# A change to a kernel

A Trainium2 kernel in raw Bass. Each change is traced through the code before it is run; then its result is given, and at the end why.

## The inputs

The reference program's inputs, by name, type and shape:

~~~text
x: float32 [625, 512]
src: int32 [10000]
dst: int32 [10000]
edge_attr_64: float32 [10000, 64]
edge_weight: float32 [10000]
node_vec1: float32 [625, 1]
L0_gnn_W_e: float32 [8, 512, 64]
L0_gnn_W_r: float32 [8, 512, 64]
L0_gnn_a: float32 [8, 320]
L0_ffn_w_gate: float32 [1408, 512]
L0_ffn_w_up: float32 [1408, 512]
L0_ffn_w_down: float32 [512, 1408]
L1_gnn_Wm: float32 [512, 256]
L1_gnn_bm: float32 [256]
L1_gnn_W1: float32 [512, 128]
L1_gnn_b1: float32 [128]
L1_gnn_gamma: float32 [128]
L1_gnn_beta: float32 [128]
L1_gnn_W2: float32 [128, 512]
L1_gnn_b2: float32 [512]
L1_ffn_gate_w: float32 [512, 8]
L1_ffn_W1: float32 [8, 512, 64]
L1_ffn_W2: float32 [8, 64, 512]
L1_ffn_W3: float32 [8, 512, 64]
L2_gnn_Ws: float32 [3, 576, 512]
L2_gnn_bs: float32 [3, 512]
L2_gnn_gammas: float32 [3, 512]
L2_gnn_betas: float32 [3, 512]
L2_ffn_Wg: float32 [512, 8]
L2_ffn_W1: float32 [8, 512, 64]
L2_ffn_b1: float32 [8, 64]
L2_ffn_W2: float32 [8, 64, 512]
L2_ffn_b2: float32 [8, 512]
L3_gnn_f_w1: float32 [64, 16]
L3_gnn_f_b1: float32 [16]
L3_gnn_f_w2: float32 [16, 16]
L3_gnn_f_b2: float32 [16]
L3_gnn_s1_w: float32 [4, 16, 512]
L3_gnn_s1_b: float32 [4, 512]
L3_gnn_b1_w: float32 [4, 16, 512]
L3_gnn_b1_b: float32 [4, 512]
L3_gnn_wq: float32 [4, 512, 512]
L3_gnn_bq: float32 [4, 512]
L3_gnn_wk: float32 [4, 512, 512]
L3_gnn_bk: float32 [4, 512]
L3_gnn_wv: float32 [4, 512, 512]
L3_gnn_bv: float32 [4, 512]
L3_gnn_wo: float32 [4, 512, 512]
L3_gnn_bo: float32 [4, 512]
L3_gnn_s2_w: float32 [4, 16, 512]
L3_gnn_s2_b: float32 [4, 512]
L3_gnn_b2_w: float32 [4, 16, 512]
L3_gnn_b2_b: float32 [4, 512]
L3_gnn_m_w1: float32 [4, 512, 512]
L3_gnn_m_b1: float32 [4, 512]
L3_gnn_m_w2: float32 [4, 512, 512]
L3_gnn_m_b2: float32 [4, 512]
L3_ffn_gate_w: float32 [8, 512]
L3_ffn_biases: float32 [8]
L3_ffn_w1: float32 [8, 512, 1024]
L3_ffn_w3: float32 [8, 512, 1024]
L3_ffn_w2: float32 [8, 1024, 512]
L3_ffn_sw1: float32 [512, 1024]
L3_ffn_sw3: float32 [512, 1024]
L3_ffn_sw2: float32 [1024, 512]
~~~

## The kernel

This version passes the check below. Parts that the changes do not touch are left out, as marked.

~~~python
from contextlib import ExitStack, contextmanager
import numpy as np
import concourse.bass as bass
from concourse import mybir
F32, F32R, BF16, I16, I32, U32 = (mybir.dt.float32, mybir.dt.float32r, mybir.dt.bfloat16,
                                  mybir.dt.int16, mybir.dt.int32, mybir.dt.uint32)
ALU, ACT, AX = mybir.AluOpType, mybir.ActivationFunctionType, mybir.AxisListType
N, E, D = 625, 10000, 512
P, NT = 125, 5
ET = E // P
GROUPS = ET // 4
CHUNKS = GROUPS // 2
PAIR_ROWS = 128 * 3053
K4 = D // 128
HEADS0, DH0 = 8, 64
# ... lines 16 to 19 left out
BANK = 512
# ... lines 21 to 23 left out
MARKS = ET // STEPS
# ... lines 25 to 41 left out
class Tally:
    def __init__(self, engine):
        self.engine, self.count, self.turn, self.per, self.base = engine, {}, None, {}, {}
    def add(self, sem, n=1):
        self.count[sem.name] = self.count.get(sem.name, 0) + n
        return self.now(sem)
    def now(self, sem):
        c = self.count.get(sem.name, 0)
        if self.turn is None:
            return c
        return self.turn * self.per.get(sem.name, 0) + c
# ... lines 53 to 55 left out
        self.turn, self.per, before = turn, per, dict(self.count)
# ... lines 57 to 63 left out
SLOT_LOADS = (0, 2, 6, 11, SLOTS_X)
# ... lines 65 to 81 left out
def groups_of(u):
    return ([(j, c, WIDTHS[u]) for j in range(2) for c in range(K4)]
            + [(2, c, D) for c in range(WIDTHS[u] // 128)])
# ... lines 85 to 115 left out
def bcast(row, at, n, parts):
    return row[bass.ds(at, n)].partition_broadcast(parts)
class Slot:
    def __init__(self, ap, filled, taken):
        self.ap, self.filled, self.taken = ap, filled, taken
class Slots:
    def __init__(self, slots, tally):
        self.slots, self.tally, self.turn = slots, tally, {"T": 0, "W": 0, "N": 0}
    def next(self, kind):
        s = self.slots[kind][self.turn[kind] % 2]
        self.turn[kind] += 1
        first = self.tally.turn is None and self.tally.count.get(s.filled.name, 0) == 0
        before = None if first else self.tally.now(s.filled)
        return s, self.tally.add(s.filled), before
    def skip(self, **kinds):
        for kind, n in kinds.items():
            for _ in range(n):
                self.next(kind)
    def align(self):
        self.turn = {"T": 0, "W": 0, "N": 0}
def program(nc, a, out, loops):
    ctx = ExitStack()
    def sb(name, shape, dt=F32):
        return ctx.enter_context(nc.sbuf_tensor(name, shape, dt))
    def passing(name, shape, dt=F32):
        with nc.sbuf_tensor(name, shape, dt) as t:
            return t
    def sem(name):
        return ctx.enter_context(nc.semaphore(name))
# ... lines 145 to 148 left out
    y_slots = nc.dram_tensor("y_slots", [ROWS_A_SLOT * SLOTS_X, D], F32, kind="Internal").ap()
# ... lines 150 to 156 stand in the diff
        CNT = CNT_ROWS[0:P, :, :]
        MASK_FLAT = sb("MASK", [P, NT * N + 1], BF16)
        MASK = MASK_FLAT[:, 0:NT * N].rearrange("p (a b) -> p a b", a=NT)
        CWP = MASK_FLAT[:, 0:4 * ET].rearrange("p (e c) -> p e c", c=4)
        G_ROWS = sb("G", [128, NT, N])
        G = G_ROWS[0:P, :, :]
# ... lines 163 to 168 stand in the diff
        PC = sb("PC", [128, 3 * K4 * BLOCKS])
# ... lines 170 to 172 left out
        ONES = sb("ONES", [128, 128])
# ... lines 174 to 188 left out
        SIDX = sb("SIDX", [128, ET], U32)
        FS_ROWS = sb("FS", [128, 9 * ET])
        FS = FS_ROWS[0:P, :].rearrange("p (r e) -> p r e", r=9)
# ... lines 192 to 204 stand in the diff
        WG = sb("WG", [128, 3, K4, 8])
        BI = sb("BI", [P, 8])
# ... lines 207 to 218 stand in the diff
            MODR = passing("MODR", [128, 2, D], F32R)
        ctx.enter_context(nc.sbuf_tensor("AR_rest", [128, PR_ + R_END], F32))
        def view(at, parts, *shape, dt=F32):
            n = 1
            for s in shape:
                n *= s
            words = n if dt in (F32, I32, U32) else (n + 1) // 2
            v = AR[0:parts, at:at + words]
            if dt != F32:
                v = v.bitcast(dt)[:, 0:n]
            if len(shape) == 1:
                return v
            names = "abc"[:len(shape)]
            return v.rearrange(f"p ({' '.join(names)}) -> p {' '.join(names)}",
                               **{k: s for k, s in zip(names[1:], shape[1:])})
# ... lines 234 to 241 left out
        HOT = [HOT0, HOT1]
# ... lines 243 to 250 left out
        Z = [WR[0:P, 0, 1, D * b:D * (b + 1)] for b in range(4)]
# ... lines 252 to 257 left out
        FIRST = WR[:, 0, 0, :]
        ERR = [FIRST[0:P, 256 * b:256 * (b + 1)].rearrange("p (a b) -> p a b", a=4) for b in range(2)]
        S1 = [FIRST[0:P, 512 + 256 * b:512 + 256 * (b + 1)].bitcast(BF16).rearrange(
            "p (a b) -> p a b", a=4) for b in range(PARTS)]
# ... lines 262 to 268 stand in the diff
        XGT = [MODW[:, b, :].rearrange("p (c n) -> p c n", c=K4) for b in range(2)]
        HTX = [MODW[:, 2 + b, :].rearrange("p (c n) -> p c n", c=K4) for b in range(2)]
        YO = [BR[:, b, :] for b in range(2)]
# ... lines 272 to 279 left out
        SEAT = FS_ROWS[0:P, 456:456 + 2 * NT]
# ... lines 281 to 290 stand in the diff
        ROW = [view(PT_ + 1250 + 512 * b, P, D) for b in range(2)]
        MF = view(KT_, P, NT, 256)
        HB = view(V_, P, NT, 128)
        HBT = view(V_ + 640, 128, N)
        GE = [[view(PT_ + 1250 + 512 * (2 * b + i), P, D) for i in range(2)] for b in range(2)]
        EMB = view(PT_, 64, N)
        EMN = view(PT_ + 625, 64, N)
        EMR = view(PT_ + 1250, 64, N)
        ZC = view(PT_ + 1875, 16, N)
# ... lines 300 to 308 stand in the diff
            return WR[:, s, j, :].rearrange("p (c n) -> p c n", c=K4)[:, :, 0:n]
        PS = ctx.enter_context(nc.psum_tensor("PS", [128, 8 * BANK], F32))
        slots = {}
        for kind, at, size in (("T", 0, BANK), ("W", 2 * BANK, 2 * BANK), ("N", 6 * BANK, BANK)):
# ... lines 313 to 319 stand in the diff
        loaded = [sem("weights_in_0"), sem("weights_in_1")]
# ... lines 321 to 327 left out
        uv_ready, hr_split = sem("uv_ready"), sem("hr_split")
        ids_in = [sem(f"edge_ids_in_{b}") for b in range(2)]
        apart_ready, from_ready, hot_built = sem("apart_ready"), sem("from_ready"), sem("hot_built")
        diff_filled, diff_taken, score_ready = sem("diff_filled"), sem("diff_taken"), sem("score_ready")
        weighed_ready = sem("weighed_ready")
        scattered = sem("scores_scattered")
# ... lines 334 to 338 left out
        graph_filled, graph_taken = sem("graph_filled"), sem("graph_taken")
# ... lines 340 to 346 stand in the diff
        bent_ready, slope_ready, bend_ready = sem("bent_ready"), sem("slope_ready"), sem("bend_ready")
# ... lines 348 to 350 left out
        weights_summed, prob_ready = sem("weights_summed"), sem("prob_ready")
        relu_ready = sem("relu_ready")
        last_prob_ready, bias_added = sem("last_prob_ready"), sem("bias_added")
        absw_ready, kept_ready, quant_ready = sem("absw_ready"), sem("kept_ready"), sem("quant_ready")
# ... lines 355 to 381 left out
        def loads(sp):
# ... lines 383 to 388 left out
            def load(mats):
                k = batch[0]
                batch[0] += 1
                if k >= 2:
                    sp.wait_ge(weights_used, k - 1)
                for dst, src in mats:
                    sp.dma_start(dst, src).then_inc(loaded[k % 2], 16)
                    landed[k % 2] += 16
            def mat(s, j, name, at=None):
                src = a[name] if at is None else a[name][at]
                return WR[:, s, j, :], src
# ... lines 400 to 410 left out
            for b in range(2):
                sp.dma_start(pair_sums[b].rearrange("(p q) c -> p (q c)", p=128)
                             .rearrange("p (a q) -> p a q", a=2),
                             FLAT[1].unsqueeze(1).broadcast_to([128, 2, 3053])).then_inc(sums_cleared, 16)
            edge_ids(0)
            edge_ids(1)
            sp.dma_start(pair_scores.rearrange("(p q) h -> p (q h)", p=128)
                         .rearrange("p (a q) -> p a q", a=8),
                         FLAT[0].unsqueeze(1).broadcast_to([128, 8, 3053])).then_inc(scores_cleared, 16)
            load([mat(1, 0, "gate", 0), mat(1, 1, "up", 0), mat(1, 2, "down", 0)])
            sp.wait_ge(hr_split, NT)
# ... lines 422 to 424 left out
            for g in range(4, GROUPS + 1):
                if g < GROUPS:
                    sp.wait_ge(edge_read, g - 3)
                    edge_rows(g)
                j = (g - 1) // 2
# ... lines 430 to 459 stand in the diff
                  (WR[:, 0, 2, 0:D], a["W2"])])
            load([mat(1, j, x) for j, x in enumerate(("e_W1", "e_W3", "e_W2"))])
            load([mat(0, j, "Wtop", j) for j in range(3)])
            load([(WR[0:64, 1, 0, 0:3 * D], a["Wbot"]), (WR[64:128, 1, 0, 0:3 * D], a["Wbot"]),
# ... lines 464 to 471 left out
            def mlp_rows(i):
# ... lines 473 to 475 left out
                sp.dma_start(BR[0:P, 2, :], bcast(a["brow"], i * 3 * D + 2 * D, D, P)).then_inc(br2_in, 16)
            sp.dma_start(EMN, bcast(a["noise"], 0, N, 64)).then_inc(noise_in, 16)
# ... lines 478 to 520 left out
            def slot_rows(b):
                lo, hi = SLOT_LOADS[b], SLOT_LOADS[b + 1]
# ... lines 523 to 538 left out
        def _(sp):
# ... lines 540 to 545 left out
        def _(pe):
            n = Tally("pe")
            psum = Slots(slots, n)
            mm = nc.tensor.matmul
            def fill(kind):
                s, _, before = psum.next(kind)
                if before is not None:
                    pe.wait_ge(s.taken, before)
                return s
# ... lines 555 to 568 left out
            def tile(t):
                return slice(P * t, P * (t + 1))
            def turn_y(ready):
                for t in range(NT):
                    s = fill("T")
                    if ready is not None:
                        pe.wait_ge(ready, n.add(ready))
                    for c in range(K4):
                        last = nc.tensor.transpose(s.ap[:, P * c:P * (c + 1)],
                                                   Y[0:P, t, 128 * c:128 * (c + 1)], ID[0:P, 0:P])
                    last.then_inc(s.filled, 1)
                all_taken("T")
            def transpose_y():
                turn_y(y_ready)
            def all_taken(kinds):
                for kind in kinds:
                    for s in slots[kind]:
                        pe.wait_ge(s.taken, n.now(s.filled))
# ... lines 587 to 641 left out
            pe.wait_ge(uv_ready, 1)
# ... lines 643 to 648 left out
            s = fill("W")
# ... lines 650 to 662 stand in the diff
                    mm(PS[0:128, at:at + size], ZB[:, 0:128], ZB[:, 0:size], start=True,
# ... lines 664 to 669 left out
            def difference(m):
                g, j = divmod(m, 4)
                if j == 0:
                    pe.wait_ge(hot_built, NT * (g + 1))
# ... lines 674 to 682 stand in the diff
# ... lines 683 to 692 left out
            pe.wait_ge(hr_split, NT)
            for m in range(ET + 4):
                if m == 4:
                    zero(ea)
                if m < ET:
                    difference(m)
                if m >= 4:
# ... lines 700 to 723 stand in the diff
            def turn_head(k):
                pe.wait_ge(weights_summed, k + 1)
                if k:
                    pe.wait_ge(heads_taken, k)
                for c in range(NT):
                    last = nc.tensor.transpose(TURNED[:, c, 0:P], SP0[k % 4][:, tile(c)], ID[0:P, 0:P])
# ... lines 730 to 735 stand in the diff
            for k in range(HEADS_ALL):
# ... lines 737 to 742 stand in the diff
                    o = fill("N")
# ... lines 744 to 753 left out
            pe.wait_ge(raw_taken, HEADS_ALL)
            pe.wait_ge(heads_taken, HEADS_ALL)
# ... lines 756 to 950 left out
            def gate(k):
# ... lines 952 to 960 left out
            def up(k):
# ... lines 962 to 975 left out
            def down(k):
# ... lines 977 to 979 left out
                n, rows = sum_of(k), rows_of(k)
# ... lines 981 to 995 left out
            def ranks():
# ... lines 997 to 999 left out
                at = 7 * BANK
# ... lines 1001 to 1029 left out
        def _(act):
# ... lines 1031 to 1033 left out
            def take(kind):
                s, k, _ = psum.next(kind)
                act.wait_ge(s.filled, k)
                return s
            def tile(t):
                return slice(P * t, P * (t + 1))
            for rows, name in ((SRC_ROWS, "src_p"), (DST_ROWS, "dst_p"), (WEIGHT_ROWS, "edge_weight")):
# ... lines 1041 to 1048 stand in the diff
                   .then_inc(small_in, 16)
            act.dma_start(BI[:, :], bcast(a["biases"], 0, 8, P)).then_inc(small_in, 16)
# ... lines 1051 to 1060 left out
            s, k, _ = psum.next("N")
            act.wait_ge(s.taken, k)
            fn(EXP_ROWS, WEIGHT_ROWS, ACT.Exp, bias=SM[0:ET, 3:4]).then_inc(exp_ready, 1)
            n.add(exp_ready)
            psum.skip(N=2)
# ... lines 1066 to 1087 stand in the diff
                    act.wait_ge(ids_in[g // 2 % 2], 32 * (g // 4 + 1))
                if q >= 4:
                    act.wait_ge(from_ready, q - 3)
                fn(APART[q % 4], IDB[g // 2 % 2][0:P, 0, 500 * (g % 2):500 * (g % 2 + 1)], ACT.Abs,
                   bias=NODE[:, 1, k:k + 1]).then_inc(apart_ready, 1)
            def from_hot(q):
                act.wait_ge(apart_ready, q + 1)
                if q >= 4:
                    act.wait_ge(hot_built, q - 3)
                fn(FROM[q % 4], APART[q % 4], ACT.Relu, bias=1.0, scale=-1.0).then_inc(from_ready, 1)
            def magnitude(m):
                if not 0 <= m < ET:
                    return
                act.wait_ge(diff_filled, m + 1)
                if m >= 4:
                    act.wait_ge(score_ready, m - 3)
                fn(Z[m % 4], DIFF[m % 4], ACT.Abs).then_inc(diff_taken, 1)
# ... lines 1105 to 1107 left out
            for g in range(GROUPS):
                b = g % 2
                m = 4 * (g - 1)
                for k in range(NT):
# ... lines 1112 to 1115 left out
                    if k == 0:
# ... lines 1117 to 1119 left out
                        fn(S1[g % PARTS][:, :, 0:64], ER[g % 4], ACT.Copy).then_inc(high_ready, 1)
                    if k == 2:
                        act.wait_ge(edge_read, g + 1)
                        fn(S1[g % PARTS][:, :, 64:128], ERR[b], ACT.Copy).then_inc(middle_ready, 1)
                    if k == 4:
                        act.wait_ge(last_ready, g + 1)
                        fn(S2[g % PARTS][:, :, 0:64], ERR[b], ACT.Copy).then_inc(low_ready, 1)
                    if k in (1, 3, 4):
                        magnitude(m + (1, 3, 4).index(k))
# ... lines 1129 to 1134 stand in the diff
            done = [0]
            def quantized(u, late=False):
                def magnitudes(k):
                    j, c, width = groups[k]
# ... lines 1139 to 1146 stand in the diff
                for k, (j, c, width) in enumerate(groups):
                    if late:
                        yield
# ... lines 1150 to 1156 stand in the diff
                    if k == len(groups) - 1:
                        done[0] += len(groups)
# ... lines 1159 to 1195 stand in the diff
                if k + 3 < HEADS_ALL:
# ... lines 1197 to 1207 stand in the diff
                pass
            psum.skip(N=NT)
            for s in slots["N"]:
                act.wait_ge(s.filled, n.now(s.filled))
            psum.align()
            def ffn_unit(chunks=K4, scaled=False, between=lambda: None):
# ... lines 1214 to 1222 left out
                if scaled:
                    for t in range(NT):
                        s = take("T")
                        fn(CT8[:, tile(t)], s.ap[0:8, 0:P], ACT.Copy).then_inc(s.taken, 1)
# ... lines 1227 to 1247 left out
            for t in range(NT):
                s, k, _ = psum.next("N")
# ... lines 1250 to 1265 left out
            for t in range(NT):
                s, k, _ = psum.next("N")
# ... lines 1268 to 1292 left out
            with act.Fori(0, BLOCKS) as i, n.loop(i, BLOCKS, loops, "block"):
# ... lines 1294 to 1297 left out
                for h in range(HEADS3):
                    psum.skip(W=1)
                    s = take("W")
                    fn(KT[:, h, :], s.ap[:, 0:N], ACT.Identity,
                       bias=PC[:, bass.ds(i * 12 + 4 + h, 1)]).then_inc(s.taken, 1)
# ... lines 1303 to 1329 left out
                for m in range(K4):
                    s = take("W")
                    fn(HT[:, m, :], s.ap[:, 0:N], ACT.Relu,
                       bias=PC[:, bass.ds(i * 12 + 8 + m, 1)]).then_inc(s.taken, 1)
# ... lines 1334 to 1371 left out
        def _(pool):
# ... lines 1373 to 1401 left out
            def put_scores(m):
                pool.wait_ge(score_ready, m + 1)
# ... lines 1404 to 1415 left out
            def signed(u):
# ... lines 1417 to 1434 stand in the diff
                    inverse_roots([t - 1])
                if k % 3 == 2 and k >= 5:
                    next(ahead, None)
# ... lines 1438 to 1502 left out
        def _(dve):
# ... lines 1504 to 1506 left out
            def take(kind):
                s, k, _ = psum.next(kind)
                dve.wait_ge(s.filled, k)
                return s
            def step(ins):
                ins.then_inc(vector_step, 1)
                dve.wait_ge(vector_step, n.add(vector_step))
# ... lines 1514 to 1519 left out
            def tile(t):
                return slice(P * t, P * (t + 1))
# ... lines 1522 to 1585 left out
            def mark(i):
# ... lines 1587 to 1595 left out
                at = slice(MARKS * i, MARKS * (i + 1))
# ... lines 1597 to 1599 left out
            def total(i):
                at = slice(MARKS * i, MARKS * (i + 1))
# ... lines 1602 to 1604 left out
                v.tensor_scalar(CW[0:P, at, 0], found[:, :, 0], 1.0, None, ALU.add).then_inc(s.taken, 1)
                dve.wait_ge(s.taken, n.now(s.filled))
                v.tensor_tensor(CW[0:P, at, 1], FS[:, 5, at], FS[:, 0, at], ALU.add).then_inc(totals_ready, 1)
            for i in range(STEPS):
# ... lines 1609 to 1612 left out
                    continue
# ... lines 1614 to 1626 stand in the diff
                                     AX.X, ALU.add))
# ... lines 1628 to 1630 left out
            v.tensor_tensor(UV[:, :, 0:8], part[0], part[1], ALU.subtract).then_inc(uv_ready, 1)
# ... lines 1632 to 1635 left out
            v.tensor_tensor(REST, s.ap[0:96, 0:N], VROW[:, :], ALU.subtract).then_inc(s.taken, 1)
            dve.wait_ge(s.taken, n.now(s.filled))
            v.tensor_copy(VROW[32:64, :], REST[32:64, :])
# ... lines 1639 to 1645 stand in the diff
                    dve.wait_ge(ids_in[g // 2 % 2], 32 * (g // 4 + 1))
                dve.wait_ge(from_ready, q + 1)
                v.scalar_tensor_tensor(
                    HOT[g % 2][0:P, k, :], IDB[g // 2 % 2][0:P, 1, 500 * (g % 2):500 * (g % 2 + 1)],
# ... lines 1650 to 1656 stand in the diff
                    dve.wait_ge(scattered, 16 * (m - SCORES_AHEAD + 1))
                v.tensor_reduce(TS[0:P, m % SCORES_AHEAD, :], Z[m % 4].rearrange("p (h d) -> p h d", d=DH0),
                                AX.X, ALU.add).then_inc(score_ready, 1)
# ... lines 1660 to 1687 left out
            dve.wait_ge(apart_ready, 1)
# ... lines 1689 to 1694 stand in the diff
                high_rest(g)
# ... lines 1696 to 1703 left out
# ... lines 1704 to 1725 stand in the diff
            def raw_scores(k):
                t, h = divmod(k, HEADS0)
                if h == 0:
                    dve.wait_ge(pairs_in[t % 2], 32 * (t // 2 + 1))
# ... lines 1730 to 1736 stand in the diff
            def shift(k):
                t, h = divmod(k, HEADS0)
                z = SH[:, t % 2, h, :]
                dve.wait_ge(raw_taken, k + 1)
# ... lines 1741 to 1744 left out
            def weighted(k):
                t, h = divmod(k, HEADS0)
                z = SP0[k % 4]
                dve.wait_ge(bend_ready, k + 1)
                dve.wait_ge(counted_ready, k + 1)
                v.tensor_tensor_reduce(out=z, in0=z, in1=BENT[k % 4], scale=1.0, scalar=0.0,
                                       op0=ALU.mult, op1=ALU.add, accum_out=HM[:, t % 2, 2, h:h + 1])\
                 .then_inc(weights_summed, 1)
            def add_heads(t):
                den = HM[:, t % 2, 3, :]
                dve.wait_ge(weights_summed, HEADS0 * (t + 1))
# ... lines 1756 to 1762 left out
                dve.wait_ge(s.taken, n.now(s.filled))
                step(v.tensor_tensor(X[0:P, t, :], X[0:P, t, :], y, ALU.add))
                stats(t, X[0:P, t, :])
# ... lines 1766 to 1771 stand in the diff
            weighted(0)
# ... lines 1773 to 1778 stand in the diff
                    weighted(k + 2)
                if k + 4 < NT * HEADS0:
# ... lines 1781 to 1787 stand in the diff
# ... lines 1788 to 1790 left out
            def ffn_unit(chunks=K4, scaled=None, scalar=None, after=None, between=lambda: None):
                for m in range(chunks):
                    s, k, _ = psum.next("W")
# ... lines 1794 to 1801 left out
                if scaled:
                    dve.wait_ge(b.taken, n.now(b.filled))
# ... lines 1804 to 2140 left out
def mat(w):
    return np.ascontiguousarray(w.reshape(K4, 128, -1).transpose(1, 0, 2)).reshape(128, -1)
# ... lines 2143 to 2219 left out
~~~

## The check

Each version is built for the chip and then run in the instruction-level simulator with its race detector on. The run must end, and the outputs must be finite and agree with the reference within bounds. A version can fail by a data race, a semaphore race, a deadlock, NaN or inf, wrong values, a read of memory that it has not written, or a refusal by the build. The simulator fills memory that was never written with NaN and refuses most reads of bytes that still belong to an earlier tile.

## Change 1, to the kernel above

~~~diff
--- before.py
+++ after.py
@@ -150,7 +150,10 @@
     with ctx:
         X = sb("X", [128, NT, D])
         Y = sb("Y", [128, NT, D])
-        XT = sb("XT", [128, K4, N])
+        HRT_LOW = passing("HRT_LOW", [128, 4, N + 1], F32R)
+        XT = sb("XT", [128, K4 * N + 4])[:, 0:K4 * N].rearrange("p (c n) -> p c n", c=K4)
+        with nc.sbuf_tensor("WR_left", [128, 2 * K4 * D], F32):
+            LEFT = passing("LEFT", [128, 2, 2, 4, P], F32R)
         WR = sb("WR", [128, 2, 3, K4 * D])
         XG = passing("XG", [128, SLOTS_X, D])
         CNT_ROWS = sb("CNT", [128, NT, N])
@@ -163,6 +166,8 @@
         EA1 = passing("EA1", [128, N])
         CONDR = sb("CONDR", [128, N], F32R)
         EA2 = sb("EA2", [128, N])
+        with nc.sbuf_tensor("MODW_high", [128, D], F32):
+            HRT_HIGH = passing("HRT_HIGH", [128, 4, N + 1], F32R)
         MODW = sb("MODW", [128, 4, D])
         BR = sb("BR", [128, 3, D])
         CS = sb("CS", [128, C_END])
@@ -192,13 +197,13 @@
         TS = sb("TS", [128, SCORES_AHEAD, HEADS0])
         CW = sb("CW", [128, ET, 2])
         NODE = sb("NODE", [P, 2, NT])
-        U8 = sb("U8", [P, NT, HEADS0])
+        U = sb("U", [P, NT, HEADS0])
         UP = sb("UP", [P, NT, HEADS0, 2])
         SH = sb("SH", [P, 2, HEADS0, 2])
         SLOPES = sb("SLOPES", [P, 2])
         BENT_SPARE = sb("BENT_SPARE", [P, N])
         VROW = sb("VROW", [96, N], BF16)
-        PRODUCT = sb("PRODUCT", [128, K4])
+        PRODUCT = sb("PRODUCT", [128, HEADS0])
         PICK = sb("PICK", [96, HEADS0], BF16)
         HM = sb("HM", [P, 2, 4, HEADS0])
         UV = sb("UV", [128, K4, 16])
@@ -207,12 +212,11 @@
         TWOS = sb("TWOS", [8, P])
         UVT = sb("UVT", [128, 3, 4 * HEADS0])
         HT_, XL_, PT_, KT_, V_, PR_ = 0, 2500, 5060, 8185, 10745, 13305
+        HR_ = 5072
         AR = passing("AR", [128, PR_ + R_END])
         HOT0 = passing("HOT0", [128, NT, 4 * P], F32R)
-        with nc.sbuf_tensor("AR_high", [128, 5072], F32):
-            HRH = passing("HRH", [128, NT, D], F32R)
-        with nc.sbuf_tensor("AR_low", [128, 7632], F32):
-            HRL = passing("HRL", [128, NT, D], F32R)
+        with nc.sbuf_tensor("AR_parts", [128, HR_], F32):
+            HR = passing("HR", [128, NT, HEADS0, 2, DH0], F32R)
         with nc.sbuf_tensor("AR_hot", [128, 10192], F32):
             HOT1 = passing("HOT1", [128, NT, 4 * P], F32R)
         with nc.sbuf_tensor("AR_blocks", [128, PR_ + NT * N], F32):
@@ -262,7 +266,12 @@
         S2 = [FIRST[0:P, 1280 + 132 * b:1280 + 132 * (b + 1)].bitcast(BF16).rearrange(
             "p (a b) -> p a b", a=4) for b in range(PARTS)]
         FLAT = [t[:, :, :].rearrange("p a b -> p (a b)")[:, 0:3053] for t in (CNT_ROWS, G_ROWS)]
-        SUMS_IN = [[view(12696 + 2500 * b + 1250 * j, P, N, 2) for j in range(2)] for b in range(2)]
+        SUMS_IN = [MODW[0:P, 1:4, :].rearrange("p a b -> p (a b)")[:, 0:2 * N].rearrange(
+            "p (q c) -> p q c", c=2), BR[0:P, :, :].rearrange("p a b -> p (a b)")[:, 0:2 * N].rearrange(
+            "p (q c) -> p q c", c=2)]
+        TWICE = BR[0:1, 1:3, :].rearrange("p a b -> p (a b)")
+        HRT = [r[:, h, :] for r in (HRT_LOW, HRT_HIGH) for h in range(4)]
+        SPREAD = WR[:, 0, 1, 0:1024].rearrange("p (h m) -> p h m", h=HEADS0)
         RING_W = [WR[:, 1 - h, j, :] for h in range(2) for j in range(3)] + [
             AR[:, K4 * D * r:K4 * D * (r + 1)] for r in range(RING - 6)]
         HID = [AR[:, K4 * D * (RING - 6) + D * b:K4 * D * (RING - 6) + D * (b + 1)] for b in range(2)]
@@ -281,10 +290,9 @@
         OWNER = FS_ROWS[:, 468:468 + SPARE]
         PIDX = ISRC[:, 0:2 * NT]
         WIDX = IDST_ROWS[:, 0:2 * SPARE].rearrange("p (u s) -> p u s", u=2)
-        TSC = [view(PT_ + 5000 * b, P, N * HEADS0) for b in range(2)]
+        TSC = [view(PT_ + 5000 * (1 - b), P, N * HEADS0) for b in range(2)]
         BENT = [view(PT_ + 12250, P, N), BENT_SPARE[:, :]] + [
             MASK_FLAT[:, 1250 * b:1250 * (b + 1)].bitcast(F32) for b in range(2)]
-        SCALED = [view(PT_ + 11250 + 500 * b, 128, K4, P) for b in range(2)]
         SP0 = [view(HT_ + 625 * b, P, N) for b in range(4)]
         PTS = [view(PT_ + 10000 + 625 * b, P, NT, P) for b in range(2)]
         SG = [view(PT_ + 625 * b, 128, N) for b in range(2)]
@@ -300,9 +308,11 @@
         COND4 = EA2
         CT8 = view(V_, 8, N)
         WTMP = view(HT_, 128, K4, D)
-        AW = [MODW[:, b, :] for b in range(2)]
-        SGN = [MODW[:, 2 + b, :] for b in range(2)]
-        SCL = [BR[:, 1 + b, :] for b in range(2)]
+        ROW0 = [FIRST[:, D * b:D * (b + 1)] for b in range(4)]
+        AW = [ROW0[0:2]] + 2 * [[MODW[:, b, :] for b in range(2)]]
+        SGN = [ROW0[2:4]] + 2 * [[MODW[:, 2 + b, :] for b in range(2)]]
+        SCL = [[WR[:, 0, 1, 1024 + D * b:1024 + D * (b + 1)] for b in range(2)]] + 2 * [
+            [BR[:, 1 + b, :] for b in range(2)]]
         ID = CS[:, C_ID:C_ID + 128]
         SEL = CS[0:8, C_SEL:C_SEL + D]
         def wm(s, j, n=D):
@@ -313,7 +323,7 @@
             slots[kind] = [Slot(PS[:, at + k * size:at + (k + 1) * size], sem(f"filled_{kind}{k}"),
                                 sem(f"taken_{kind}{k}")) for k in range(2)]
         DIFF = [PS[0:P, BANK * b:BANK * b + D] for b in (0, 1, 6, 7)]
-        RAW = PS[0:P, 2 * BANK:2 * BANK + N]
+        RAW = PS[0:P, 2 * BANK:2 * BANK + N + 1]
         TURNED = PS[0:P, 4 * BANK:4 * BANK + 640].rearrange("p (c n) -> p c n", c=NT)
         x_in, consts_in, index_in, arow_in, small_in = map(sem, (
             "x_in", "consts_in", "index_in", "arow_in", "small_in"))
@@ -340,7 +350,7 @@
         high_ready, middle_ready, low_ready = sem("high_ready"), sem("middle_ready"), sem("low_ready")
         last_ready = sem("last_ready")
         edge_read = sem("edge_read")
-        sums_in = [sem("pair_sums_in_0"), sem("pair_sums_in_1")]
+        sums_in = sem("pair_sums_in")
         sums_merged = sem("sums_merged")
         pairs_in = [sem("pair_scores_in_0"), sem("pair_scores_in_1")]
         scaled_ready, raw_filled, raw_taken = sem("scaled_ready"), sem("raw_filled"), sem("raw_taken")
@@ -430,30 +440,31 @@
                 if g % 2 and 2 <= j < CHUNKS:
                     sp.wait_ge(hot_built, 5 * 2 * (j - 1))
                     edge_ids(j)
-            sp.wait_ge(hot_built, 5 * GROUPS)
             for b in range(2):
                 sp.wait_ge(sums_scattered[b], 16 * ET // 2)
             for t in range(NT):
-                if t >= 2:
-                    sp.wait_ge(sums_merged, t - 1)
+                if t:
+                    sp.wait_ge(sums_merged, t)
                 for b in range(2):
                     for lo, hi in zip(WIDE_ROWS, WIDE_ROWS[1:]):
-                        sp.dma_start(SUMS_IN[t % 2][b][lo:hi].rearrange("p q c -> p (q c)"),
+                        sp.dma_start(SUMS_IN[b][lo:hi].rearrange("p q c -> p (q c)"),
                                      pair_sums[b][N * (P * t + lo):N * (P * t + hi), :].rearrange(
-                                         "(p q) c -> p (q c)", q=N)).then_inc(sums_in[t % 2], 16)
+                                         "(p q) c -> p (q c)", q=N)).then_inc(sums_in, 16)
             def scores_of(t):
                 for lo, hi in zip(WIDE_ROWS, WIDE_ROWS[1:]):
                     sp.dma_start(TSC[t % 2][lo:hi], pair_scores[N * (P * t + lo):N * (P * t + hi), :].rearrange(
                         "(p q) h -> p (q h)", q=N)).then_inc(pairs_in[t % 2], 16)
+            sp.wait_ge(diff_filled, ET)
             sp.wait_ge(scattered, 16 * ET)
+            scores_of(0)
             sp.wait_ge(graph_taken, 1)
-            scores_of(0)
-            sp.wait_ge(sums_merged, NT)
             scores_of(1)
-            load([mat(0, 0, "gate", 1), mat(0, 1, "up", 1), mat(0, 2, "down", 1)])
             for t in range(2, NT):
                 sp.wait_ge(raw_taken, HEADS0 * (t - 1))
                 scores_of(t)
+            sp.wait_ge(raw_filled, HEADS0 * NT)
+            sp.wait_ge(quant_ready, len(groups_of(0)))
+            load([mat(0, 0, "gate", 1), mat(0, 1, "up", 1), mat(0, 2, "down", 1)])
             load([mat(1, 0, "gate", 2), mat(1, 1, "up", 2), mat(1, 2, "down", 2)])
             sp.dma_start(ROWS, bcast(a["rows"], 0, R_END, P)).then_inc(rows_in, 16)
             load([(WR[:, 0, 0, 0:K4 * 256], a["Wm"]), (WR[:, 0, 1, 0:K4 * 128], a["W1"]),
@@ -650,13 +661,12 @@
             wide(s, 96, K4, lambda k: V3[:, k, :], lambda k: XT[:, k, :])
             weights_done()
             s = fill("N")
-            pe.wait_ge(arow_in, 32)
-            for c in range(K4):
-                last = mm(s.ap[:, c:c + 1], MODW[0:1, 3, 128 * c:128 * (c + 1)], ONES[0:1, 0:1],
+            pe.wait_ge(arow_in, 80)
+            for h in range(HEADS0):
+                last = mm(s.ap[:, h:h + 1], TWICE[:, 128 * h:128 * (h + 1)], ONES[0:1, 0:1],
                           start=True, stop=True)
             last.then_inc(s.filled, 1)
             all_taken("N")
-            turn_y(None)
             ea = [(2 * BANK, MAIN), (3 * BANK, TAIL), (4 * BANK, MAIN), (5 * BANK, TAIL)]
             def zero(banks):
                 for at, size in banks:
@@ -674,9 +684,9 @@
                 if m >= 4:
                     pe.wait_ge(diff_taken, m - 3)
                 for k in range(NT):
-                    for half in (HRH, HRL):
-                        last = mm(DIFF[m % 4], HOT[g % 2][0:P, k, tile(j)], half[0:P, k, :],
-                                  start=(k == 0 and half is HRH), stop=(k == NT - 1 and half is HRL))
+                    for b in range(2):
+                        last = mm(DIFF[m % 4], HOT[g % 2][0:P, k, tile(j)], HR[0:P, k, :, b, :],
+                                  start=(k == 0 and b == 0), stop=(k == NT - 1 and b == 1))
                 last.then_inc(diff_filled, 1)
             def edge_sums(e):
                 g, j = divmod(e, 4)
@@ -700,24 +710,47 @@
                     edge_sums(m - 4)
             close(ea)
             pe.wait_ge(diff_taken, ET)
+            for t in range(NT):
+                for q in range(2):
+                    s = fill("T")
+                    for h in range(4 * q, 4 * q + 4):
+                        last = nc.tensor.transpose(s.ap[:, P * (h % 4):P * (h % 4 + 1)],
+                                                   HR[0:P, t, h, :, :].rearrange("p b d -> p (b d)").bitcast(F32), ID[0:P, 0:P])
+                    last.then_inc(s.filled, 1)
+            all_taken("T")
             pe.wait_ge(graph_taken, 1)
             def quantized(u):
                 for k, (j, c, width) in enumerate(groups_of(u)):
                     g = fill("T")
                     pe.wait_ge(absw_ready, n.add(absw_ready))
-                    mm(g.ap[:, 0:width], ONES[:, :], AW[k % 2][:, 0:width], start=True, stop=True)\
+                    mm(g.ap[:, 0:width], ONES[:, :], AW[u][k % 2][:, 0:width], start=True, stop=True)\
                         .then_inc(g.filled, 1)
                     yield
+            left_at = []
+            def left(u):
+                if u == 0:
+                    pe.wait_ge(uv_ready, 3)
+                if u >= 2 * NT:
+                    return
+                t, q = divmod(u, 2)
+                s = fill("T")
+                for h in range(4):
+                    last = mm(s.ap[:, P * h:P * (h + 1)], SPREAD[:, 4 * q + h, :],
+                              HRT[4 * q + h][:, tile(t)].bitcast(F32), start=True, stop=True)
+                last.then_inc(s.filled, 1)
+                left_at.append((s, n.now(s.filled)))
             def raw(k):
-                t, h = divmod(k, HEADS0)
+                u, h = divmod(k, 4)
                 if h == 0:
-                    pe.wait_ge(scaled_ready, t + 1)
+                    s, at = left_at[u]
+                    pe.wait_ge(s.taken, at)
                 if k:
                     pe.wait_ge(raw_taken, k)
-                half = slice(DH0 * (h % 2), DH0 * (h % 2 + 1))
+                h = k % HEADS0
                 for c0, c1 in ((0, MAIN), (MAIN, N)):
-                    mm(RAW[:, c0:c1], SCALED[t % 2][half, h // 2, :], XT[half, h // 2, c0:c1],
-                       start=True, stop=False)
+                    for b in range(2):
+                        mm(RAW[:, c0:(c1 + 1) // 2 * 2], LEFT[:, u % 2, b, h % 4, :],
+                           HRT[h][:, c0:(c1 + 1) // 2 * 2], start=(b == 0), stop=False)
                     last = mm(RAW[:, c0:c1], PICK[:, h:h + 1].broadcast_to([96, P]), VROW[:, c0:c1],
                               start=False, stop=True)
                 last.then_inc(raw_filled, 1)
@@ -730,6 +763,8 @@
                 last.then_inc(heads_turned, 1)
             HEADS_ALL = NT * HEADS0
             ahead = quantized(0)
+            left(0)
+            left(1)
             for k in range(4):
                 raw(k)
             turn_head(0)
@@ -737,6 +772,8 @@
                 h = k % HEADS0
                 if k + 4 < HEADS_ALL:
                     raw(k + 4)
+                if k % 4 == 1:
+                    left((k + 7) // 4)
                 if k + 1 < HEADS_ALL:
                     turn_head(k + 1)
                 if h == 0:
@@ -1041,8 +1078,12 @@
                 act.dma_start(rows, a[name].rearrange("p e -> (p e)").rearrange("(m q) -> m q", q=P))\
                    .then_inc(index_in, 16)
             act.dma_start(IDST[:, :], a["dst_p"].bitcast(U32)).then_inc(index_in, 16)
-            act.dma_start(MODW[:, :, :], bcast(a["arow"], 0, 4 * D, 128).rearrange(
-                "p (a b) -> p a b", a=4)).then_inc(arow_in, 16)
+            act.dma_start(MODW[:, 1:3, :], bcast(a["arow"], 0, 2 * D, 128).rearrange(
+                "p (a b) -> p a b", a=2)).then_inc(arow_in, 16)
+            act.dma_start(MODW[:, 0, :], bcast(a["arow"], 2 * D, D, 128)).then_inc(arow_in, 16)
+            for b in range(2):
+                act.dma_start(TWICE.rearrange("p (h b d) -> p h b d", h=HEADS0, b=2)[:, :, b, :],
+                              bcast(a["arow"], 3 * D, D, 1).rearrange("p (h d) -> p h d", d=DH0))                   .then_inc(arow_in, 16)
             act.dma_start(BR[:, 0, :], bcast(a["arow"], 4 * D, D, 128)).then_inc(arow_in, 16)
             for j in range(3):
                 act.dma_start(WG[:, j], a[f"gate_{j}"].rearrange("p (c n) -> p c n", c=K4))\
@@ -1066,22 +1107,17 @@
             transpose_y()
             for t in range(NT):
                 s = take("N")
-                fn(HRH[0:P, t, :], s.ap[0:P, :], ACT.Copy)
+                fn(HR[0:P, t, :, 0, :], s.ap[0:P, :].rearrange("p (h d) -> p h d", d=DH0), ACT.Copy)
                 fn(Y[0:P, t, :], s.ap[0:P, :], ACT.Copy).then_inc(s.taken, 1)
             for t in range(NT):
                 s = take("N")
                 fn(HE[:, t, :], s.ap[0:P, :], ACT.Copy).then_inc(s.taken, 1)
             psum.skip(T=ET // 4, W=STEPS + 1)
             s = take("N")
-            fn(U8[:, :, :], s.ap[0:P, 0:8 * NT].rearrange("p (t h) -> p t h", t=NT), ACT.Copy, scale=0.8)\
+            fn(U[:, :, :], s.ap[0:P, 0:8 * NT].rearrange("p (t h) -> p t h", t=NT), ACT.Copy)\
                 .then_inc(s.taken, 1)
             s = take("N")
-            fn(PRODUCT[:, :], s.ap[:, 0:K4], ACT.Copy).then_inc(s.taken, 1)
-            act.wait_ge(s.taken, n.now(s.filled))
-            for t in range(NT):
-                s = take("T")
-                fn(XT[:, :, tile(t)], s.ap[:, 0:4 * P].rearrange("p (c n) -> p c n", c=K4), ACT.Copy)\
-                    .then_inc(s.taken, 1)
+            fn(PRODUCT[:, :], s.ap[:, 0:HEADS0], ACT.Copy).then_inc(s.taken, 1)
             def apart(q):
                 g, k = divmod(q, NT)
                 if k == 0 and g % 2 == 0:
@@ -1129,6 +1165,14 @@
                 magnitude(m + 3)
             for m in range(ET - 4, ET):
                 magnitude(m)
+            act.wait_ge(sums_merged, NT)
+            for t in range(NT):
+                for rows in (HRT_LOW, HRT_HIGH):
+                    s = take("T")
+                    if t == 0:
+                        fn(rows[:, :, N:N + 1], s.ap[:, 0:4].unsqueeze(2), ACT.Copy, scale=0.0)
+                    fn(rows[:, :, tile(t)], s.ap[:, 0:4 * P].rearrange("p (h n) -> p h n", h=4), ACT.Copy)\
+                        .then_inc(s.taken, 1)
             act.wait_ge(graph_filled, 1)
             fn(EA1[:, :], PS[:, 2 * BANK:2 * BANK + N], ACT.Copy)
             fn(EA2[0:65, :], PS[0:65, 4 * BANK:4 * BANK + N], ACT.Copy).then_inc(graph_taken, 1)
@@ -1139,8 +1183,8 @@
                     if done[0] + k >= 2:
                         act.wait_ge(quant_ready, done[0] + k - 1)
                     w = wm((u + 1) % 2, j)[:, c, 0:width]
-                    fn(AW[k % 2][:, 0:width], w, ACT.Abs).then_inc(absw_ready, 1)
-                    fn(SGN[k % 2][:, 0:width], w, ACT.Sign)
+                    fn(AW[u][k % 2][:, 0:width], w, ACT.Abs).then_inc(absw_ready, 1)
+                    fn(SGN[u][k % 2][:, 0:width], w, ACT.Sign)
                 groups = groups_of(u)
                 act.wait_ge(loaded[(u + 1) % 2], n.now(loaded[(u + 1) % 2]) + 48)
                 magnitudes(0)
@@ -1150,7 +1194,7 @@
                     elif k + 1 < len(groups):
                         magnitudes(k + 1)
                     s = take("T")
-                    fn(SCL[k % 2][:, 0:width], s.ap[:, 0:width], ACT.Copy, bias=1e-5, scale=1.0 / 128)\
+                    fn(SCL[u][k % 2][:, 0:width], s.ap[:, 0:width], ACT.Copy, bias=1e-5, scale=1.0 / 128)\
                         .then_inc(s.taken, 1)
                     if late and k + 1 < len(groups):
                         magnitudes(k + 1)
@@ -1159,37 +1203,31 @@
                     if not late:
                         yield
             n.add(loaded[0], 32)
-            def scaled(t):
-                if t == 0:
-                    act.wait_ge(sums_merged, NT)
-                if t >= 2:
-                    act.wait_ge(raw_filled, HEADS0 * (t - 1))
-                for c in range(K4):
-                    last = fn(SCALED[t % 2][:, c, :], XT[:, c, tile(t)], ACT.Copy, scale=PRODUCT[:, c:c + 1])
-                last.then_inc(scaled_ready, 1)
-            def bent(k):
-                t, h = divmod(k, HEADS0)
-                act.wait_ge(raw_taken, k + 1)
-                if k >= 4:
-                    act.wait_ge(weights_summed, k - 3)
-                fn(BENT[k % 4], SP0[k % 4], ACT.Relu, bias=U8[:, t, h:h + 1], scale=0.8)\
-                    .then_inc(bent_ready, 1)
+            def left(u):
+                if u >= 2 * NT:
+                    return
+                s = take("T")
+                if u == 0:
+                    act.wait_ge(hot_built, NT * GROUPS)
+                if u >= 2:
+                    act.wait_ge(raw_filled, 4 * (u - 1))
+                fn(LEFT[:, u % 2, 0, :, :], s.ap[:, 0:4 * P].rearrange("p (h n) -> p h n", h=4), ACT.Copy)\
+                    .then_inc(scaled_ready, 1)
             def exp_scores(k):
                 t, h = divmod(k, HEADS0)
                 act.wait_ge(negmax_ready, n.add(negmax_ready))
                 act.wait_ge(bent_ready, k + 1)
                 fn(SP0[k % 4], SP0[k % 4], ACT.Exp, bias=SH[:, t % 2, h, 0:1], scale=0.2).then_inc(slope_ready, 1)
-                fn(BENT[k % 4], BENT[k % 4], ACT.Exp, bias=SH[:, t % 2, h, 1:2]).then_inc(bend_ready, 1)
+                fn(BENT[k % 4], BENT[k % 4], ACT.Exp, bias=SH[:, t % 2, h, 1:2], scale=0.8).then_inc(bend_ready, 1)
             def turned_head(k):
                 act.wait_ge(heads_turned, k + 1)
                 fn(PTS[k % 2], TURNED[:, :, 0:P], ACT.Copy).then_inc(heads_taken, 1)
             HEADS_ALL = NT * HEADS0
-            scaled(0)
-            scaled(1)
-            for k in range(4):
-                bent(k)
-                if k:
-                    exp_scores(k - 1)
+            left(0)
+            left(1)
+            for k in range(3):
+                exp_scores(k)
+            act.wait_ge(uv_ready, 3)
             ahead = quantized(0, late=True)
             turned_head(0)
             for k in range(HEADS_ALL):
@@ -1197,11 +1235,8 @@
                     exp_scores(k + 3)
                 if k + 1 < HEADS_ALL:
                     turned_head(k + 1)
-                if k + 4 < HEADS_ALL:
-                    bent(k + 4)
-                t, h = divmod(k, HEADS0)
-                if h == 0 and 1 <= t < NT - 1:
-                    scaled(t + 1)
+                if k % 4 == 2:
+                    left((k + 6) // 4)
                 if k == 2 or (k % 3 == 0 and k):
                     next(ahead, None)
             for _ in ahead:
@@ -1417,18 +1452,29 @@
                 for k, (j, c, width) in enumerate(groups_of(u)):
                     w = wm((u + 1) % 2, j)[:, c, 0:width]
                     pool.wait_ge(kept_ready, n.add(kept_ready))
-                    g.tensor_tensor(w, SCL[k % 2][:, 0:width], SGN[k % 2][:, 0:width], ALU.mult)\
+                    g.tensor_tensor(w, SCL[u][k % 2][:, 0:width], SGN[u][k % 2][:, 0:width], ALU.mult)\
                      .then_inc(quant_ready, 1)
                     yield
+            def bent(k):
+                t, h = divmod(k, HEADS0)
+                pool.wait_ge(raw_taken, k + 1)
+                if k >= 4:
+                    pool.wait_ge(weights_summed, k - 3)
+                g.tensor_scalar(BENT[k % 4], SP0[k % 4], U[:, t, h:h + 1], 0.0, ALU.add, ALU.max)\
+                 .then_inc(bent_ready, 1)
             def counted(k):
                 pool.wait_ge(slope_ready, k + 1)
                 g.tensor_tensor(SP0[k % 4], SP0[k % 4], CNT[:, k // HEADS0, :], ALU.mult).then_inc(counted_ready, 1)
             pool.wait_ge(sums_merged, NT)
             ahead = signed(0)
-            for k in range(3):
-                counted(k)
+            for k in range(4):
+                bent(k)
+                if k:
+                    counted(k - 1)
             for k in range(NT * HEADS0):
                 t, h = divmod(k, HEADS0)
+                if k + 4 < NT * HEADS0:
+                    bent(k + 4)
                 if k + 3 < NT * HEADS0:
                     counted(k + 3)
                 if h == 2 and t:
@@ -1614,13 +1660,13 @@
                 t = i - NT
                 s, k, _ = psum.next("N")
                 dve.wait_ge(s.taken, k)
-                v.tensor_tensor(HRL[0:P, t, :], Y[0:P, t, :], HRH[0:P, t, :].bitcast(F32), ALU.subtract)\
-                 .then_inc(hr_split, 1)
+                v.tensor_tensor(HR[0:P, t, :, 1, :], Y[0:P, t, :].rearrange("p (h d) -> p h d", d=DH0),
+                                HR[0:P, t, :, 0, :].bitcast(F32), ALU.subtract).then_inc(hr_split, 1)
             total(STEPS - 1)
             psum.skip(N=NT)
-            dve.wait_ge(arow_in, 32)
+            dve.wait_ge(arow_in, 80)
             dve.wait_ge(loaded[0], 32)
-            for k, (w, r) in enumerate(((0, MODW[:, 0, :]), (1, BR[:, 0, :]), (0, MODW[:, 1, :]))):
+            for k, (w, r) in enumerate(((0, MODW[:, 1, :]), (1, BR[:, 0, :]), (0, MODW[:, 2, :]))):
                 step(v.tensor_tensor(WTMP, wm(0, w), r.unsqueeze(1).broadcast_to([128, K4, D]),
                                      ALU.mult))
                 step(v.tensor_reduce(UVT[:, k, :], WTMP.rearrange("p c (h d) -> p (c h) d", d=DH0),
@@ -1639,7 +1685,6 @@
             step(v.tensor_copy(VROW[64:96, :], REST[64:96, :]))
             step(v.tensor_tensor(REST[64:96, :], REST[64:96, :], VROW[64:96, :], ALU.subtract))
             v.tensor_copy(VROW[64:96, :], REST[64:96, :])
-            psum.skip(T=NT)
             def hot(q):
                 g, k = divmod(q, NT)
                 if k == 0 and g % 2 == 0:
@@ -1650,7 +1695,7 @@
                     NODE[:, 0, k:k + 1], FROM[q % 4], ALU.is_equal, ALU.subtract).then_inc(hot_built, 1)
             def weighed(m):
                 dve.wait_ge(diff_taken, m + 1)
-                v.tensor_tensor(Z[m % 4], Z[m % 4], MODW[0:P, 2, :], ALU.mult).then_inc(weighed_ready, 1)
+                v.tensor_tensor(Z[m % 4], Z[m % 4], MODW[0:P, 0, :], ALU.mult).then_inc(weighed_ready, 1)
             def scored(m):
                 dve.wait_ge(weighed_ready, m + 1)
                 if m >= SCORES_AHEAD:
@@ -1689,6 +1734,13 @@
             for b in range(PARTS):
                 v.memset(S2[b][:, :, 64:65], 1.0)
             v.memset(ZB, 0.0)
+            def merge(t):
+                if not 0 <= t < NT:
+                    return
+                dve.wait_ge(sums_in, 64 * (t + 1))
+                one, two = SUMS_IN
+                v.tensor_tensor(CNT[:, t, :], one[:, :, 0], two[:, :, 0], ALU.add)
+                v.tensor_tensor(G[:, t, :], one[:, :, 1], two[:, :, 1], ALU.add).then_inc(sums_merged, 1)
             for g in range(GROUPS + 1):
                 m = 4 * (g - 1)
                 hots(g, (0, 1))
@@ -1704,22 +1756,33 @@
                 onehot(m + 2)
                 tile_scores(m + 3)
                 onehot(m + 3)
+                merge(g - (GROUPS + 1 - NT))
             tile_scores(ET)
-            for t in range(NT):
-                dve.wait_ge(sums_in[t % 2], 64 * (t // 2 + 1))
-                one, two = SUMS_IN[t % 2]
-                v.tensor_tensor(CNT[:, t, :], one[:, :, 0], two[:, :, 0], ALU.add)
-                v.tensor_tensor(G[:, t, :], one[:, :, 1], two[:, :, 1], ALU.add).then_inc(sums_merged, 1)
-            dve.wait_ge(sums_merged, NT)
+            dve.wait_ge(score_ready, ET)
             v.memset(SLOPES[:, 0:1], -0.2)
             v.memset(SLOPES[:, 1:2], -0.8)
             v.memset(UP[:, :, :, 0:1], 0.0)
-            step(v.tensor_scalar(UP[:, :, :, 1], U8[:, :, :], -1.0, None, ALU.mult))
+            step(v.tensor_scalar(UP[:, :, :, 1], U[:, :, :], -0.8, None, ALU.mult))
+            for lo in (0, DH0):
+                rows = slice(lo, lo + DH0)
+                v.tensor_tensor(
+                    SPREAD[rows, :, :].rearrange("p h (b d) -> p h b d", b=2),
+                    ID[rows, rows].unsqueeze(1).unsqueeze(1).broadcast_to([DH0, HEADS0, 2, DH0]),
+                    PRODUCT[rows, :].unsqueeze(2).unsqueeze(3).broadcast_to([DH0, HEADS0, 2, DH0]),
+                    ALU.mult).then_inc(uv_ready, 1)
+            psum.skip(T=2 * NT)
+            def left(u):
+                if u >= 2 * NT:
+                    return
+                s, _, _ = psum.next("T")
+                dve.wait_ge(scaled_ready, u + 1)
+                v.tensor_tensor(LEFT[:, u % 2, 1, :, :], s.ap[:, 0:4 * P].rearrange("p (h n) -> p h n", h=4),
+                                LEFT[:, u % 2, 0, :, :].bitcast(F32), ALU.subtract).then_inc(s.taken, 1)
             def quantized(u):
                 for k, (j, c, width) in enumerate(groups_of(u)):
                     s = psum.next("T")
                     dve.wait_ge(s[0].taken, s[1])
-                    w, z = AW[k % 2][:, 0:width], SCL[k % 2][:, 0:width]
+                    w, z = AW[u][k % 2][:, 0:width], SCL[u][k % 2][:, 0:width]
                     step(v.scalar_tensor_tensor(w, w, 2.0, z, ALU.mult, ALU.is_gt))
                     v.tensor_tensor(z, z, w, ALU.mult).then_inc(kept_ready, 1)
                     yield
@@ -1730,7 +1793,7 @@
                 dve.wait_ge(raw_filled, k + 1)
                 if k >= 4:
                     dve.wait_ge(heads_turned, k - 3)
-                v.tensor_tensor_reduce(out=SP0[k % 4], in0=RAW,
+                v.tensor_tensor_reduce(out=SP0[k % 4], in0=RAW[:, 0:N],
                                        in1=TSC[t % 2].rearrange("p (d h) -> p d h", h=HEADS0)[:, :, h],
                                        scale=1.0, scalar=-1.0e28, op0=ALU.add, op1=ALU.max,
                                        accum_out=HM[:, t % 2, 0, h:h + 1]).then_inc(raw_taken, 1)
@@ -1766,6 +1829,8 @@
                 if t:
                     norm_y(t - 1)
             ahead = quantized(0)
+            left(0)
+            left(1)
             for k in range(4):
                 raw_scores(k)
                 shift(k)
@@ -1773,6 +1838,8 @@
             weighted(1)
             for k in range(NT * HEADS0):
                 t, h = divmod(k, HEADS0)
+                if k % 4 == 3:
+                    left((k + 5) // 4)
                 if k + 4 < NT * HEADS0:
                     raw_scores(k + 4)
                 if k + 2 < NT * HEADS0:
@@ -1781,7 +1848,7 @@
                     shift(k + 4)
                 if h == 2 and t:
                     add_heads(t - 1)
-                if k % 3 == 2 and k >= 5:
+                if k % 3 == 1 and k >= 4:
                     next(ahead, None)
             for _ in ahead:
                 pass
~~~

### Trace

1. Hunks in order.
- Layout: HRT_LOW under XT (XT gains 4 words), LEFT inside WR, HRT_HIGH inside MODW/BR, U8 becomes U, PRODUCT is [128,8], and HRH/HRL become HR.
- Views: SUMS_IN moves to MODW[1:4] and BR. TWICE, SPREAD, ROW0 and per-unit AW/SGN/SCL are new, the TSC halves swap, and SCALED goes.
- RAW gets N+1 columns. `sums_in` becomes one semaphore.
- SP: the hot_built wait goes, the sums queue is single, and scores and weight loads are reordered.
- PE: product by head, transposes of HR, `left`, and raw in F32R.
- ACT: arow DMAs, HR, HRT, `left`, and no bent.
- Pool: bent.
- DVE: HR low parts, merge in the edge loop, SPREAD, `left`, and a new quantized phase.

2. Layout. HRT_LOW is 4*626 = 2504 words, exactly the new XT. LEFT begins at word 2*2048 of WR and takes 2*2*4*125 = 2000 words, inside WR[:,0,2] (2048). HRT_HIGH begins at MODW word 512 and ends at 3016, while MODW+BR has 3584. HR takes 5*8*2*64 = 5120 words, 5072 to 10192, where HRH and HRL stood; HOT1 starts at 10192. The declared sizes grow by 8 words per partition in all.

3. arow. The DMAs add 16+16+2*16+16 = 80, and both printed waits ask for 80, the full total. MODW 1 and 2 hold arow 0 and D, MODW 0 holds arow 2D, and `weighed` now reads MODW 0. TWICE holds each head's 64 values twice in BR[0:1,1:3].

4. Could the first SUMS_IN load overwrite MODW/BR before UVT and the product read them, now that `sp.wait_ge(hot_built, 5 * GROUPS)` is gone? At g=19 SP has j=9 and waits hot_built 80. Group 15's one-hots come after UVT on DVE, and refilling HOT[g%2] follows earlier differences, which PE issues after the product and its `all_taken("N")`. MODW 0, still in use, lies outside SUMS_IN.

5. merge. GROUPS=20, so g=16..20 gives t=0..4. At g=16 DVE waits for sums_in 64. SP needs edge_read 16 and hot_built 80; DVE has built 85 by then. SP also needs both sums_scattered totals. Whether Pool issues those scatters before later put_scores is in lines left out. Each t adds 64; load t waits sums_merged t, so the single buffer is never overwritten early. Other aliases of CNT and G during the loop are not printed.

6. Scores. TSC[0] is 13185 to 18185. Its load waits diff_filled ET (so all HOT builds and reads of HR by differences) and scattered. TSC[1], 8185 to 13185, overlaps HR, which the new transposes read. It waits graph_taken, which ACT gives after taking all ten T fills, so those reads have ended. Whether 17696 to 18185, loaded earlier than before, has another tenant is not printed.

7. Transposes. PE waits diff_taken ET before using banks 0 and 1. ACT waits sums_merged 5 before writing HRT_HIGH over SUMS_IN. Column 625 is written as 0 times a finite transposed value, so the even width 626 reads no unwritten word. PE's `all_taken("T")` covers all ten copies.

8. Arithmetic. HRT[h] rows are 64 high parts, then 64 low. SPREAD[lo+d',h,b*64+d] is PRODUCT where d'=d, so `left` yields product*(high+low) in both halves. ACT stores its rounded part and DVE the remainder, and two matmuls against HRT give full times full. Bent is max(raw+u,0), the exponent scales by 0.8, and UP is -0.8u: the same function as before.

9. SPREAD. It lies over Z 0 and 1 and is written after score_ready ET. Inputs and output start at partition 0 or 64 together, and each operand has three free dims. uv_ready goes 1, 2, 3; PE and ACT wait for 3. SCL[0] over Z 2 and 3 is written after that too. ROW0 lies over ERR, S1 and S2, and ACT has passed graph_filled.

10. T slot order. ACT: L2 at k=2, Q0 at 3, L3 then Q1 at 6, Q2 at 9, L4 at 10, Q3 at 12, L5 at 14, Q4 at 15, L6 and Q5 at 18, Q6 at 21, L7 at 22, Q7 at 24, L8 at 26, Q8 at 27, L9 and Q9 at 30. DVE: L2 at 3, Q0 at 4, L3 and Q1 at 7, Q2 at 10, L4 at 11, Q3 at 13, L5 at 15, Q4 at 16, L6 and Q5 at 19, Q6 at 22, L7 at 23, Q7 at 25, L8 at 27, Q8 at 28, L9 and Q9 at 31. The orders are identical, and the DVE change to k%3==1 is what keeps them so. PE has L2 at 1, L3 at 5, L4 at 9; its Q positions are left out, and a step at k%3==2 placed after `left` would give the same order. DVE skips 2*NT=10, matching ten ACT takes.

11. Does the head pipeline stall? raw(8) at PE k=4 needs left(2): PE k=1, ACT k=2, DVE k=3. ACT reaches k=2's left after turned_head(3), which needs turn_head(3) at PE k=2 and weighted(3) at DVE k=1. Pool bent(k+4) needs raw_taken k+5 and weights_summed k+1, both given by DVE by loop k. counted(k+3) needs exp_scores(k+3) at ACT k, which needs bent k+3, issued one loop earlier. At the end, the `left` that asks for u=10 (PE k=33, ACT k=34, DVE k=35) returns everywhere. No cycle.

12. LEFT reuse: ACT left(u) waits raw_filled 4(u-1), the last read of u-2. DVE waits scaled_ready u+1 and alone increments taken, one per fill, so `left_at` counts agree. ACT and DVE read that bank in sequence, so the Trainium skill's PSUM collision rule (two engines on one bank and quadrant at once) is met.

13. SP0/BENT hand-offs: raw_taken orders Pool's read, bent_ready orders ACT's in-place exp, slope_ready orders counted, and weights_summed frees BENT. Pool touches only SBUF here; the Trainium skill gives GpSimd no PSUM access.

14. Weights into WR[0] now wait raw_filled 40 and all quant_ready, so reads of LEFT, HRT, SPREAD, AW[0] and SCL[0] have ended. Unit 1's quantization waits on that load, which also protects HRT_HIGH from AW[1].

15. Operands: HR[0:P,k,:,b,:] is a three-dim moving operand of 512 values into a flat 512 output, with contiguous runs of 64. RAW at 626 stays inside banks 2 and 3, and each instruction inside one. The third matmul covers 625 columns; column 625 is never read.

16. Forecast: no printed line yields a failure. The riskiest new accesses are the HRT_HIGH writes over SUMS_IN, closed by `act.wait_ge(sums_merged, NT)`, and the in-loop merge, whose Pool ordering is unprinted. A hang there is the main remaining risk; the expectation is a pass.

Verdict before the run: it passes the check (chance of passing: 70 in 100).

### Result

The version failed with a data race.

~~~text
RaceCondition: Single-core race (core 0)
WRITE(AR) without proper synchronization with prior op READ(HR) which is PE instruction #1427, but this WRITE is only synchronized with PE instructions through #1368. The current op is SDMA packets on HWDGE queue of SP (qSPDynamicHW) engines 0,1,2,3,4,5,6,7,8,9,10,11,12,13,14,15 (#91 on engine 0).
Prior Instruction I-2141 :  PE Matmult out=[dt.float32@PS_set+250:[[4096, 128], [1, 125]]] in=[dt.float32@CS_set:[[777, 125], [1, 125]], dt.float32@HR_set+4864:[[5120, 125], [1, 128]]] start_tensor_calc=True stop_tensor_calc=True is_transpose=True tile_size=(128, 128) tile_position=(0, 0) 
Current Instruction I-178 :  SP DMACopy wait:S[scores_scattered]>=1280 out=[dt.float32@AR_set+10060:[[18041, 112], [1, 5000]]] in=[dt.float32@pair_scores_set:[[5000, 112], [1, 5000]]] queue=qSPDynamicHW mode=Copy oob_is_err=True cce_op=AluOpType.bypass single_packet=False ant_dge_precooked=True  update:S[pair_scores_in_0]+=16
~~~

## Trying a fix

The message sets SP's load of `TSC[0]` against a PE transpose of `HR`. `TSC[0]` is `view(PT_ + 5000 * (1 - b))` with b = 0 and `PT_` = 5060, so it covers AR words 10060 to 15060; step 6 put it at 13185. `HR` covers 5072 to 10192. They share 132 words. The named read starts at HR word 4864 = 4 * 1024 + 6 * 128 (t = 4, h = 6), AR 9936 to 10064; h = 7 takes 10064 to 10192. `scores_of(0)` follows only `diff_filled` and `scattered`; the transposes come after the last difference. The change put this load before `graph_taken`. With the views where they are, a repair needs an order after the transposes: `graph_taken` gives it, as ACT first waits for all ten T fills. Moving the view by 132 words would run into `PTS` at 15060. `scores_of(1)` already waits.

~~~diff
--- before.py
+++ after.py
@@ -457,6 +457,6 @@
             sp.wait_ge(diff_filled, ET)
             sp.wait_ge(scattered, 16 * ET)
+            sp.wait_ge(graph_taken, 1)
             scores_of(0)
-            sp.wait_ge(graph_taken, 1)
             scores_of(1)
             for t in range(2, NT):
~~~

ACT increments `graph_taken` after its ten T takes, so the load of `TSC[0]` now follows every transpose of `HR` and every edge sum. ACT reaches that increment without any pair scores, so no cycle arises, and no count or space changes. The remaining risk is a second fault in the new head pipeline, such as `LEFT`, `SPREAD` or the T slot order, which the first run may not have reached. Chance of passing: 70 in 100.

The patched version passed the check.

The run confirms that loading `TSC[0]` after `graph_taken` removes the race; the patched version was not run on a chip. It cures the fault but gives up the overlap of that load with the transposes, the HRT copies and the EA1 and EA2 copies. "follows only" is false: SP had also passed `sums_scattered` and `sums_merged` waits, none after the transposes.

## Why change 1 failed

A load over an aliased buffer has to be ordered after the last read of the old tenant, and the change both added a later read and put the load over those words ahead of `graph_taken`. Before it, AR words 10060 to 10192 belonged to `HRL`, which in the printed lines only the differences read. `TSC[1]` lay over them, and both `scores_of(0)` and `scores_of(1)` stood after `graph_taken`.

The Trainium skill's overview calls unsynchronised access to the same memory a real hazard. On a chip, scores landing first would enter HRT for heads 6 and 7 of the last tile; not run.

The trace in hindsight. Step 6 went wrong: "TSC[0] is 13185 to 18185 ... TSC[1], 8185 to 13185, overlaps HR". It took 8185 for `PT_`, which is `KT_`; the printed tuple gives `PT_` 5060. Step 2 had already written that HR ends at 10192, so the correct base would have shown a start of 10060 below it at once.

Step 6 did name the hazard, since it noticed that "the new transposes read" HR and that `graph_taken` ends those reads, but it applied this to `TSC[1]` alone. Its doubt about "17696 to 18185" concerned words that `TSC[0]` never touches. Step 16's "no printed line yields a failure" is therefore false as well, and it ranked an unprinted ordering as the main risk, when the printed constants decided the case. The patched version puts both loads behind the wait that step 6 had trusted for one.

To carry over. When a change gives an old buffer a later reader, moves an aliasing view, or moves an aliasing load ahead of a wait, recompute both ranges from the printed offset constants, then check that the load's waits cover the last read of the words they share.
